# Graph network forward pass: mean aggregation, Möbius messages, SchNet convolution, normalisation

A Trainium2 kernel in raw Bass, and a series of changes to it. Each change is traced through the code, then its result is given.

The kernel runs a graph network as a chain of passes, each with its own SBUF buffers and semaphores and a closing `nc.all_engine_barrier`. Edge passes such as `mobius_pass` walk blocks of S = 7 slots of P * G = 512 lanes: SP loads metadata, GpSimd gathers and scatters rows, and ScalarE and VectorE share the arithmetic. Node passes such as `schnet_nodes` walk batches of 512 rows over SN = 4 slots; `schnet_nodes` has TensorE products in PSUM. `pipeline` runs each engine's stages at a fixed depth behind the newest slot, and `done(t)` and `freed(t, k)` turn a step number into a semaphore bound that includes an initial credit of 8. Inside VectorE and ScalarE, `Steps` counts increments on a private semaphore and waits where an instruction depends on an earlier one of the same engine.

## The inputs

The reference program's inputs, by name, type and shape:

~~~text
x: float32 [100000, 128]
src: int32 [50000]
dst: int32 [50000]
edge_attr_20: float32 [50000, 20]
edge_weight: float32 [50000]
L0_gnn_W_self0: float32 [128, 128]
L0_gnn_b_self0: float32 [128]
L0_gnn_W_neigh0: float32 [128, 128]
L0_gnn_W_self1: float32 [128, 128]
L0_gnn_b_self1: float32 [128]
L0_gnn_W_neigh1: float32 [128, 128]
L2_gnn_W_in2f: float32 [128, 128]
L2_gnn_b_in2f: float32 [128]
L2_gnn_W_f1: float32 [128, 20]
L2_gnn_b_f1: float32 [128]
L2_gnn_W_f2: float32 [128, 128]
L2_gnn_b_f2: float32 [128]
L2_gnn_W_o1: float32 [128, 128]
L2_gnn_b_o1: float32 [128]
L2_gnn_W_o2: float32 [128, 128]
L2_gnn_b_o2: float32 [128]
L3_gnn_W: float32 [256, 128]
L3_gnn_b: float32 [128]
~~~

## The kernel

This version passes the check below. Parts that the changes do not touch are left out, as marked.

~~~python
from contextlib import ExitStack
import concourse.bass as bass
from concourse import mybir
P = 128
D = 128
N = 100000
E = 50000
G = 4
S = 7
LANES = P * G
C = S * -(-E // (LANES * S))
MAIN = C // S
TAIL_MAX = E // S + 1
FIELDS = 5
SRC, OUT, CONT, RDEG, DST = range(FIELDS)
PARTS = ((SRC, OUT + 1), (CONT, RDEG + 1), (DST, DST + 1))
E_PAD = LANES * C + C + S * (TAIL_MAX + 1)
NB = 4
BN = P * NB
BATCHES = -(-N // BN)
NP = BATCHES * BN
SN = 4
WITH = BATCHES // C
assert WITH * C == BATCHES
JG = 4
GE = P * JG
JH = JG // 2
HE = P * JH
SG = 4
GROUPS = SG * -(-E // (GE * SG))
RBF = 20
DUMMY = NP
AGG_ROWS = NP + GE + 1
EPS_LN = 1e-5
EPS = 1e-7
ONE_MINUS_SQ = float.fromhex("0x1.fffff8p-1")
F32 = mybir.dt.float32
I32 = mybir.dt.int32
ALU = mybir.AluOpType
ACT = mybir.ActivationFunctionType
AX = mybir.AxisListType.X
RED = bass.bass_isa.ReduceOp
CREDIT = 8
def done(t):
    return t + 1 + CREDIT
def freed(t, k):
    return t + 1 + CREDIT - k
def pipeline(blocks, slots, eng, stages, main=None):
    depth = max(stage[0] for stage in stages)
    every = [stage for stage in stages if len(stage) == 2]
    peel = max(1, -(-depth // slots))
    for s in range(peel * slots):
        for d, f, *_ in stages:
            if s >= d:
                f((s - d) // slots, (s - d) % slots)
    def loop(first, last, stages):
        with eng.Fori(first, last) as b:
            for u in range(slots):
                for d, f, *_ in stages:
                    back = (u - d) // slots
                    f(b + back if back else b, (u - d) % slots)
    if main is not None:
        loop(peel, main, stages)
    loop(peel if main is None else main, blocks, every)
    for s in range(depth):
        for d, f in every:
            if s < d:
                back = (s - d) // slots
                f(blocks + back if back else blocks, (s - d) % slots)
def held(eng, sem, value, hold):
    eng.wait_ge(sem, value)
    eng.sem_inc(hold, 1)
class Steps:
    def __init__(self, eng, sem):
        self.eng, self.sem, self.n = eng, sem, 0
    def do(self, ins):
        ins.then_inc(self.sem, 1)
        self.n += 1
    def settle(self):
        if self.n:
            self.eng.wait_ge(self.sem, self.n)
    def step(self, ins):
        self.do(ins)
        self.settle()
    def restart(self):
        if self.n:
            self.settle()
            self.eng.sem_clear(self.sem)
            self.n = 0
def lanes_of(v, n):
    return v.rearrange("p (g o) -> p g o", o=1).to_broadcast([P, n, D])
def over_rows(v, n):
    return v.rearrange("p (o d) -> p o d", o=1).to_broadcast([P, n, D])
def flat(t):
    return t[:].rearrange("p r d -> p (r d)")
def blocks_of(eng, tail):
    return eng.value_load(tail[0:1, 0:1], min_val=1, max_val=TAIL_MAX + 1) + MAIN
ZC = 2048
def clear_table(eng, table, zeros, cleared):
    line = table.rearrange("n d -> (n d)")
    total, at, count = table.shape[0] * table.shape[1], 0, 0
    while at < total:
        n = min(P * ZC, total - at)
        n -= n % P if n > P else 0
        eng.dma_start(line[at:at + n].rearrange("(p c) -> p c", p=P), zeros[:, 0:n // P]).then_inc(cleared, 16)
        at += n
        count += 1
    return count
def gnn_kernel(nc, a, out):
    x = a["x"]
    with ExitStack() as whole:
        def keep(name, shape, dt=F32):
            return whole.enter_context(nc.sbuf_tensor(name, shape, dt))
        meta = [nc.dram_tensor(f"meta{lo}", [S * (MAIN + TAIL_MAX + 1), P, (hi - lo) * G], I32, kind="Internal").ap()
                for lo, hi in PARTS]
        t_mean, t_part, t_z, x1, x2, x3 = (
            nc.dram_tensor(n, [NP, D], F32, kind="Internal").ap() for n in ("t_mean", "t_part", "t_z", "x1", "x2", "x3"))
        t_agg = nc.dram_tensor("t_agg", [AGG_ROWS, D], F32, kind="Internal").ap()
# ... lines 119 to 135 left out
def prepare(nc, a, meta, zeros, t_mean, ident, consts, tail, w, w_f1, col, biases):
    with ExitStack() as ctx:
# ... lines 138 to 140 left out
        def sb(name, shape, dt=F32):
            return ctx.enter_context(nc.sbuf_tensor(name, shape, dt))
        def sem(name):
            sems.append(nc.alloc_semaphore("pre_" + name))
            return sems[-1]
# ... lines 146 to 153 left out
        W = sb("W", [P, G, C + 2])
        NS = sb("NS", [P, G, C + 1])
        SM = sb("SM", [P, G, C + 1])
# ... lines 157 to 172 left out
        ps = [ctx.enter_context(nc.psum_tensor(f"pre_ps{k}", [P, 512], F32)) for k in range(4)]
# ... lines 174 to 229 left out
        def _(act):
            act.preload_act_table_set("natural_log_exp_and_others")
            act.wait_ge(s_zero, 1)
            count = clear_table(act, t_mean, zeros, s_zeroed)
            act.wait_ge(s_zeroed, 16 * count)
        @block.gpsimd
        def _(pool):
            pool.memset(ident[:], 0.0).then_inc(s_pool, 1)
            held(pool, s_pool, 1, s_hold)
            pool.affine_select(out=ident[:], in_=ident[:], compare_op=ALU.not_equal, fill=1.0, base=0,
                               pattern=[[-1, P]], channel_multiplier=1).then_inc(s_pool, 1)
            held(pool, s_lead, 1, s_hold)
            pool.partition_all_reduce(allr[:, 0:1], lead[:, 0:1], P, RED.max).then_inc(s_red, 1)
            pool.partition_all_reduce(allr[:, 1:2], lead[:, 1:2], P, RED.add).then_inc(s_red, 1)
        @block.tensor
        def _(pe):
            pe.wait_ge(s_w, 16 * 22)
            pe.matmul(ps[0][:, 0:D], raw["s0"][:], raw["s1t"][:], start=True, stop=True).then_inc(s_prod, 1)
            pe.matmul(ps[1][:, 0:D], raw["n0"][:], raw["s1t"][:], start=True, stop=False)
            pe.matmul(ps[1][:, 0:D], raw["s0"][:], raw["n1t"][:], start=False, stop=True).then_inc(s_prod, 1)
            pe.matmul(ps[2][:, 0:D], raw["n0"][:], raw["n1t"][:], start=True, stop=True).then_inc(s_prod, 1)
            pe.wait_ge(s_wide, 1)
            pe.matmul(ps[3][:, 0:D], bwide[:], raw["s1t"][:], start=True, stop=True).then_inc(s_prod, 1)
            pe.matmul(ps[3][:, D:2 * D], bwide[:], raw["n1t"][:], start=True, stop=True).then_inc(s_prod, 1)
# ... lines 254 to 343 left out
def mean_pass(nc, meta, tail, source, table, zeros, tables):
    with ExitStack() as ctx:
# ... lines 346 to 348 left out
        def sb(n, shape, dt=F32):
            return ctx.enter_context(nc.sbuf_tensor("mean_" + n, shape, dt))
        def sem(n):
            sems.append(nc.alloc_semaphore("mean_" + n))
            return sems[-1]
# ... lines 354 to 360 left out
        def _(sp):
            n = blocks_of(sp, tail)
            pipeline(n, S, sp, [(0, lambda b, u: load_meta(sp, mt, meta, b, u, scattered, meta_in, s_hold))])
            for u in range(S):
                held(sp, scattered[u], n * (16 * G), s_hold)
        @block.gpsimd
        def _(pool):
            def gather(b, u):
                held(pool, meta_in[u], b * 48 + 48, s_hold)
                gather_rows(pool, source, mt[u], SRC, msg[u], gathered[u])
            def scatter(b, u):
                held(pool, s_row, done(b * S + u), s_hold)
                scatter_rows(pool, table, mt[u], row[u], scattered[u])
            pipeline(blocks_of(pool, tail), S, pool, [(0, gather), (3, scatter)])
        @block.vector
        def _(dve):
            n = blocks_of(dve, tail)
            dve.memset(run[S - 1][:], 0.0).then_inc(s_sum, CREDIT)
            with dve.Fori(0, n) as b:
                for u in range(S):
                    dve.wait_ge(gathered[u], b * (16 * G) + 16 * G)
                    dve.wait_ge(s_row, freed(b * S + u, S))
                    dve.wait_ge(s_sum, done(b * S + u - 1))
                    for g in range(G):
                        ins = dve.scalar_tensor_tensor(run[u][:, g, :], run[u - 1][:, g, :], mf[u][:, CONT, g:g + 1],
                                                       msg[u][:, g, :], ALU.mult, ALU.add)
                    ins.then_inc(s_sum, 1)
        @block.scalar
        def _(act):
            n = blocks_of(act, tail)
            act.sem_inc(s_row, CREDIT)
            count = sum(clear_table(act, t[NP:], zeros, s_zeroed) for t in tables if t.shape[0] > NP)
            def clear(b, u):
                rows = NP // C
                for t in tables:
                    act.dma_start(t[bass.ds((b * S + u) * rows, rows)].rearrange("(p r) d -> p (r d)", p=P),
                                  zeros[:, 0:rows * D // P]).then_inc(s_zeroed, 16)
            def scale(b, u):
                act.wait_ge(s_sum, done(b * S + u))
                act.wait_ge(meta_in[u], b * 48 + 48)
                for g in range(G):
                    ins = act.activation(row[u][:, g, :], run[u][:, g, :], ACT.Copy, scale=mf[u][:, RDEG, g:g + 1])
                ins.then_inc(s_row, 1)
            pipeline(n, S, act, [(0, clear, True), (0, scale)], MAIN)
            act.wait_ge(s_zeroed, 16 * (count + len(tables) * C))
def second_mean_pass(nc, meta, tail, x, t_mean, t_part, t_z, ident, w):
    with ExitStack() as ctx:
# ... lines 408 to 410 left out
        def sb(n, shape, dt=F32):
            return ctx.enter_context(nc.sbuf_tensor("two_" + n, shape, dt))
        def sem(n):
            sems.append(nc.alloc_semaphore("two_" + n))
            return sems[-1]
        H = range(WITH)
# ... lines 417 to 422 left out
        p_x, p_m, p_v = ([ctx.enter_context(nc.psum_tensor(f"two_{n}{h}", [P, BN], F32)) for h in H] for n in "xmv")
        p_r, p_z = (ctx.enter_context(nc.psum_tensor(f"two_{n}", [P, BN], F32)) for n in ("pr", "pz"))
# ... lines 425 to 429 left out
        def step(b, u):
            return b * S + u
# ... lines 432 to 458 left out
        def _(pool):
            def gather(b, u):
                held(pool, meta_in[u], b * 48 + 48, s_hold)
                gather_rows(pool, t_mean, mt[u], SRC, msg[u], gathered[u])
            def scatter(b, u):
                held(pool, s_z, done(step(b, u)), s_hold)
                scatter_rows(pool, t_z, mt[u], zr[u], scattered[u])
            pipeline(blocks_of(pool, tail), S, pool, [(0, gather), (3, scatter)])
# ... lines 467 to 572 left out
def sage_nodes(nc, t_part, t_z, x1, x2):
    with ExitStack() as ctx:
# ... lines 575 to 577 left out
        def sb(n, shape, dt=F32):
            return ctx.enter_context(nc.sbuf_tensor("sage_" + n, shape, dt))
        def sem(n):
            sems.append(nc.alloc_semaphore("sage_" + n))
            return sems[-1]
# ... lines 583 to 589 left out
        IT = BATCHES // SN
        block = ctx.enter_context(nc.Block())
        @block.sync
        def _(sp):
            def load(i, u):
                held(sp, s_v, freed(i * SN + u, SN), s_hold)
                sp.dma_start(flat(part[u]), node_view(t_part, i * SN + u)).then_inc(loaded[u], 16)
                sp.dma_start(flat(z[u]), node_view(t_z, i * SN + u)).then_inc(loaded[u], 16)
            pipeline(IT, SN, sp, [(0, load)])
# ... lines 599 to 629 left out
        def _(dve):
            c = Steps(dve, s_dve)
            for s in (s_v, s_st, s_nb):
                dve.sem_inc(s, CREDIT)
            def values(i, u):
                t = i * SN + u
                dve.wait_ge(loaded[u], i * 32 + 32)
                dve.wait_ge(s_o1, freed(t, SN))
                dve.tensor_tensor(v[u][:], part[u][:], z[u][:], ALU.add).then_inc(s_v, 1)
                dve.wait_ge(s_v, done(t))
                norm_factors_begin(dve, c, v[u], st[u], mv[u], arg[u]).then_inc(s_st, 1)
                c.restart()
            def bias(i, u):
                dve.wait_ge(s_rs, done(i * SN + u))
                dve.scalar_tensor_tensor(rs[u][:, 2, :], mv[u][:, :, 0], -1.0, rs[u][:, 0, :], ALU.mult, ALU.mult).then_inc(s_nb, 1)
            pipeline(IT, SN, dve, [(0, values), (1, bias)])
        @block.gpsimd
        def _(pool):
            pool.sem_inc(s_o2, CREDIT)
            def double(i, u):
                held(pool, s_o1, done(i * SN + u), s_hold)
                held(pool, stored[u], i * 32 + CREDIT, s_hold)
                pool.tensor_tensor(o2[u][:], o1[u][:], lanes_of(rs[u][:, 1, :], NB), ALU.mult).then_inc(s_o2, 1)
            pipeline(IT, SN, pool, [(0, double)])
def mobius_pass(nc, meta, tail, x1, x2, consts):
    with ExitStack() as ctx:
# ... lines 656 to 658 left out
        def sb(n, shape, dt=F32):
            return ctx.enter_context(nc.sbuf_tensor("mob_" + n, shape, dt))
        def sem(n):
            sems.append(nc.alloc_semaphore("mob_" + n))
            return sems[-1]
# ... lines 664 to 683 left out
        def _(sp):
            n = blocks_of(sp, tail)
            pipeline(n, S, sp, [(0, lambda b, u: load_meta(sp, mt, meta, b, u, scattered, meta_in, s_hold))])
            for u in range(S):
                held(sp, scattered[u], n * (16 * G), s_hold)
        @block.gpsimd
        def _(pool):
            def gather(b, u):
                held(pool, meta_in[u], b * 48 + 48, s_hold)
                gather_rows(pool, x1, mt[u], SRC, xs[u], gathered[u])
                gather_rows(pool, x1, mt[u], DST, xd[u], gathered[u])
            def scatter(b, u):
                held(pool, s_row, done(b * S + u), s_hold)
                scatter_rows(pool, x2, mt[u], row[u], scattered[u])
            pipeline(blocks_of(pool, tail), S, pool, [(0, gather), (5, scatter)])
        @block.scalar
        def _(act):
# ... lines 701 to 704 left out
            def square(k, src, u):
                for g in range(G):
                    ins = act.activation(junk[:, k, g, :], src[u][:, g, :], ACT.Square, accum_out=nrm[u][:, k, g:g + 1])
                return ins
            def squares(b, u):
                t = b * S + u
                act.wait_ge(gathered[u], b * (32 * G) + 32 * G)
                act.wait_ge(s_nb, freed(t, S))
                act.wait_ge(s_sq, done(t - 1))
                square(0, xs, u)
                square(1, xd, u).then_inc(s_sq, 1)
            def message_part(b, u):
                act.wait_ge(s_ab, done(b * S + u))
                for g in range(G):
                    ins = act.activation(msg[u][:, g, :], xd[u][:, g, :], ACT.Copy, scale=q[u][:, 7, g:g + 1])
                ins.then_inc(s_part, 1)
            def message_square(b, u):
                act.wait_ge(s_msg, done(b * S + u))
                act.wait_ge(s_msq, done(b * S + u - 1))
                square(2, msg, u).then_inc(s_msq, 1)
            def run_square(b, u):
                act.wait_ge(s_run, done(b * S + u))
                act.wait_ge(s_rsq, done(b * S + u - 1))
                square(3, run, u).then_inc(s_rsq, 1)
            def logs(b, u):
                act.wait_ge(s_cd, done(b * S + u))
                c.step(act.activation(lg[u][:, 1, :], lg[u][:, 0, :], ACT.Ln))
                c.step(act.activation(lg[u][:, 2, :], lg[u][:, 1, :], ACT.Exp, scale=0.5))
                c.do(act.activation(lg[u][:, 4, :], lg[u][:, 0, :], ACT.Ln, bias=one, scale=-1.0))
                act.activation(lg[u][:, 3, :], lg[u][:, 2, :], ACT.Ln, bias=one).then_inc(s_log, 1)
                c.restart()
            def exps(b, u):
                act.wait_ge(s_arg, done(b * S + u))
                act.activation(q[u][:, 10, :], q[u][:, 9, :], ACT.Exp).then_inc(s_exp, 1)
            def value_part(b, u):
                act.wait_ge(s_vc, done(b * S + u))
                for g in range(G):
                    ins = act.activation(v[u][:, g, :], run[u][:, g, :], ACT.Copy, scale=q[u][:, 21, g:g + 1])
                ins.then_inc(s_vpart, 1)
            def rstd(b, u):
                act.wait_ge(s_st, done(b * S + u))
                c.step(act.activation(rs[u][:, 0, :], mv[u][:, :, 1], ACT.Ln, bias=eps_ln))
                act.activation(rs[u][:, 1, :], rs[u][:, 0, :], ACT.Exp, scale=-0.5).then_inc(s_rs, 1)
                c.restart()
            def norm(b, u):
                act.wait_ge(s_nb, done(b * S + u))
                act.wait_ge(meta_in[u], b * 48 + 48)
                for g in range(G):
                    ins = act.activation(row[u][:, g, :], v[u][:, g, :], ACT.Identity, bias=rs[u][:, 2, g:g + 1], scale=rs[u][:, 1, g:g + 1])
                ins.then_inc(s_row, 1)
            pipeline(blocks_of(act, tail), S, act,
                     [(0, squares), (4, exps), (1, message_part), (4, value_part), (1, message_square), (4, rstd),
                      (2, run_square), (3, logs), (4, norm)])
        @block.vector
        def _(dve):
            c = Steps(dve, s_dve)
            c.do(dve.memset(run[S - 1][:], 0.0))
            c.step(dve.memset(nrm[S - 1][:, 3, :], 0.0))
            c.restart()
            for s in (s_ab, s_msg, s_run, s_cd, s_arg, s_st, s_vc, s_nb):
                dve.sem_inc(s, CREDIT)
            ts, tt, stt = dve.tensor_scalar, dve.tensor_tensor, dve.scalar_tensor_tensor
            def message_factors(b, u):
                dve.wait_ge(gathered[u], b * (32 * G) + 32 * G)
                dve.wait_ge(s_row, freed(b * S + u, S))
                k = q[u]
                for g in range(G):
                    c.do(dve.tensor_tensor_reduce(out=prod_m[:, g, :], in0=xs[u][:, g, :], in1=xd[u][:, g, :], scale=1.0,
                                                  scalar=0.0, op0=ALU.mult, op1=ALU.add, accum_out=k[:, 0, g:g + 1]))
                c.settle()
                c.do(ts(k[:, 1, :], k[:, 0, :], -2.0, 1.0, ALU.mult, ALU.add))
                dve.wait_ge(s_sq, done(b * S + u))
                c.step(tt(k[:, 2, :], nrm[u][:, 0, :], nrm[u][:, 1, :], ALU.mult))
                c.step(tt(k[:, 2, :], k[:, 2, :], k[:, 1, :], ALU.add))
                c.do(tt(k[:, 3, :], k[:, 1, :], nrm[u][:, 1, :], ALU.add))
                c.step(ts(k[:, 2, :], k[:, 2, :], EPS, None, ALU.max))
                c.step(dve.reciprocal(k[:, 5, :], k[:, 2, :]))
                c.do(tt(k[:, 6, :], k[:, 3, :], k[:, 5, :], ALU.mult))
                stt(k[:, 7, :], nrm[u][:, 0, :], -1.0, k[:, 5, :], ALU.add, ALU.mult).then_inc(s_ab, 1)
            def messages(b, u):
                c.settle()
                dve.wait_ge(s_part, done(b * S + u))
                for g in range(G):
                    ins = stt(msg[u][:, g, :], xs[u][:, g, :], q[u][:, 6, g:g + 1], msg[u][:, g, :], ALU.mult, ALU.add)
                ins.then_inc(s_msg, 1)
            def scan(b, u):
                t = b * S + u
                dve.wait_ge(s_msq, done(t))
                dve.wait_ge(s_run, done(t - 1))
                prev, cont, m2 = run[u - 1], mf[u][:, CONT, :], nrm[u][:, 2, :]
                for g in range(G):
                    c.do(dve.tensor_tensor_reduce(out=prod_s[:, g, :], in0=prev[:, g, :], in1=msg[u][:, g, :], scale=1.0,
                                                  scalar=0.0, op0=ALU.mult, op1=ALU.add, accum_out=sc[:, 0, g:g + 1]))
                if not (isinstance(b, int) and b == 0 and u == 0):
                    dve.wait_ge(s_rsq, done(t - 1))
                c.step(tt(sc[:, 1, :], nrm[u - 1][:, 3, :], cont, ALU.mult))
                c.do(ts(sc[:, 6, :], sc[:, 1, :], -1.0, 1.0, ALU.mult, ALU.add))
                c.do(tt(sc[:, 4, :], sc[:, 1, :], m2, ALU.mult))
                c.step(stt(sc[:, 2, :], sc[:, 0, :], 2.0, cont, ALU.mult, ALU.mult))
                c.do(stt(sc[:, 3, :], sc[:, 2, :], 1.0, m2, ALU.add, ALU.add))
                c.step(stt(sc[:, 5, :], sc[:, 2, :], 1.0, sc[:, 4, :], ALU.add, ALU.add))
                c.step(ts(sc[:, 5, :], sc[:, 5, :], EPS, None, ALU.max))
                c.do(tt(sc[:, 3, :], sc[:, 3, :], cont, ALU.mult))
                c.step(dve.reciprocal(sc[:, 7, :], sc[:, 5, :]))
                c.do(tt(sc[:, 9, :], sc[:, 6, :], sc[:, 7, :], ALU.mult))
                c.step(tt(sc[:, 8, :], sc[:, 3, :], sc[:, 7, :], ALU.mult))
                c.step(tt(prod_s[:], prev[:], lanes_of(sc[:, 8, :], G), ALU.mult))
                for g in range(G):
                    ins = stt(run[u][:, g, :], msg[u][:, g, :], sc[:, 9, g:g + 1], prod_s[:, g, :], ALU.mult, ALU.add)
                ins.then_inc(s_run, 1)
            def clip(b, u):
                dve.wait_ge(s_rsq, done(b * S + u))
                ts(lg[u][:, 0, :], nrm[u][:, 3, :], EPS * EPS, ONE_MINUS_SQ, ALU.max, ALU.min).then_inc(s_cd, 1)
            def arguments(b, u):
                dve.wait_ge(s_log, done(b * S + u))
                k = q[u]
                c.step(stt(k[:, 8, :], lg[u][:, 3, :], 2.0, lg[u][:, 4, :], ALU.mult, ALU.subtract))
                tt(k[:, 9, :], k[:, 8, :], mf[u][:, RDEG, :], ALU.mult).then_inc(s_arg, 1)
            def value_factors(b, u):
                k = q[u]
                for g in range(G):
                    c.do(dve.tensor_tensor_reduce(out=prod_v[:, g, :], in0=xd[u][:, g, :], in1=run[u][:, g, :], scale=1.0,
                                                  scalar=0.0, op0=ALU.mult, op1=ALU.add, accum_out=k[:, 11, g:g + 1]))
                c.do(dve.reciprocal(k[:, 12, :], lg[u][:, 2, :]))
                dve.wait_ge(s_exp, done(b * S + u))
                c.step(ts(k[:, 13, :], k[:, 10, :], 1.0, None, ALU.add))
                c.step(dve.reciprocal(k[:, 13, :], k[:, 13, :]))
                c.step(stt(k[:, 13, :], k[:, 10, :], -1.0, k[:, 13, :], ALU.add, ALU.mult))
                c.step(tt(k[:, 13, :], k[:, 13, :], k[:, 12, :], ALU.mult))
                c.step(stt(k[:, 13, :], nrm[u][:, 3, :], EPS * EPS, k[:, 13, :], ALU.is_gt, ALU.mult))
                c.do(tt(k[:, 14, :], k[:, 13, :], k[:, 13, :], ALU.mult))
                c.step(tt(k[:, 15, :], k[:, 13, :], k[:, 11, :], ALU.mult))
                c.do(tt(k[:, 14, :], k[:, 14, :], nrm[u][:, 3, :], ALU.mult))
                c.do(ts(k[:, 17, :], nrm[u][:, 1, :], -1.0, 1.0, ALU.mult, ALU.add))
                c.step(ts(k[:, 15, :], k[:, 15, :], 2.0, 1.0, ALU.mult, ALU.add))
                c.do(tt(k[:, 16, :], nrm[u][:, 1, :], k[:, 14, :], ALU.mult))
                c.do(tt(k[:, 18, :], k[:, 15, :], k[:, 14, :], ALU.add))
                c.step(tt(k[:, 17, :], k[:, 17, :], k[:, 13, :], ALU.mult))
                c.step(tt(k[:, 16, :], k[:, 16, :], k[:, 15, :], ALU.add))
                c.step(ts(k[:, 16, :], k[:, 16, :], EPS, None, ALU.max))
                c.step(dve.reciprocal(k[:, 19, :], k[:, 16, :]))
                c.do(tt(k[:, 20, :], k[:, 18, :], k[:, 19, :], ALU.mult))
                tt(k[:, 21, :], k[:, 17, :], k[:, 19, :], ALU.mult).then_inc(s_vc, 1)
            def values(b, u):
                k = q[u]
                c.settle()
                c.step(ts(k[:, 20, :], k[:, 20, :], 1.0, None, ALU.add))
                dve.wait_ge(s_vpart, done(b * S + u))
# ... lines 853 to 858 left out
                for g in range(G):
                    ins = dve.bn_aggr(out=mv[u][:, g, :], in_=st[u][:, g, :])
                ins.then_inc(s_st, 1)
            def bias(b, u):
                dve.wait_ge(s_rs, done(b * S + u))
                stt(rs[u][:, 2, :], mv[u][:, :, 0], -1.0, rs[u][:, 1, :], ALU.mult, ALU.mult).then_inc(s_nb, 1)
                c.restart()
            pipeline(blocks_of(dve, tail), S, dve,
                     [(4, arguments), (1, message_factors), (4, value_factors), (1, messages), (4, values), (3, clip),
                      (2, scan), (4, bias)])
def schnet_edges(nc, a, x2, t_agg, ident, w, w_f1, col, biases, half, one):
    with ExitStack() as ctx:
# ... lines 871 to 873 left out
        def sb(n, shape, dt=F32):
            return ctx.enter_context(nc.sbuf_tensor("se_" + n, shape, dt))
        def sem(n):
            sems.append(nc.alloc_semaphore("se_" + n))
            return sems[-1]
        RG = range(SG)
# ... lines 880 to 900 left out
        p_t, p_z, p_w, p_h = (ctx.enter_context(nc.psum_tensor(f"se_p{k}", [P, GE], F32)) for k in "tzwh")
        p_s = [ctx.enter_context(nc.psum_tensor(f"se_s{k}", [P, GE], F32)) for k in range(2)]
# ... lines 903 to 909 left out
        IT = GROUPS // SG
        block = ctx.enter_context(nc.Block())
        @block.sync
        def _(sp):
            def load(i, u):
                t = i * SG + u
                if not (isinstance(i, int) and i == 0):
                    held(sp, added[u], i * (16 * JG), s_hold)
                held(sp, s_z, freed(t, SG), s_hold)
                held(sp, s_wij, freed(t, SG), s_hold)
                held(sp, s_eq, freed(t, SG), s_hold)
                held(sp, s_msg, freed(t, SG), s_hold)
                sp.dma_start(ic[u][:], a["e_idx"][bass.ds(t * P, P)]).then_inc(cols_in[u], 16)
                sp.dma_start(wc[u][:], a["e_w"][bass.ds(t * P, P)]).then_inc(rest_in[u], 16)
                sp.dma_start(ft[u][:], a["attr_t"][:, bass.ds(t * GE, GE)]).then_inc(rest_in[u], 16)
                sp.dma_start(srow[u][:], a["src_row"][bass.ds(t, 1)].to_broadcast([P, GE])).then_inc(rest_in[u], 16)
            pipeline(IT, SG, sp, [(0, load)])
            for u in RG:
                held(sp, added[u], 16 * JG * IT, s_hold)
# ... lines 929 to 1002 left out
        def _(act):
# ... lines 1004 to 1007 left out
            def softplus(i, u):
                t = i * SG + u
                act.wait_ge(s_z, done(t))
                act.wait_ge(s_sp, freed(t, SG))
                act.activation(ab[u][:], p_z[:], ACT.Abs, bias=col[:, 0:1]).then_inc(s_abs, 1)
                act.wait_ge(s_abs, done(t))
                c.step(act.activation(ab[u][:], ab[u][:], ACT.Exp, scale=-1.0))
                act.activation(ab[u][:], ab[u][:], ACT.Ln, bias=half, scale=0.5).then_inc(s_ln, 1)
                act.wait_ge(s_tr, done(t))
                act.wait_ge(s_h, freed(t, SG))
                act.activation(xt[u][:], p_t[:], ACT.Copy).then_inc(s_xt, 1)
# ... lines 1019 to 1033 left out
        def _(dve):
# ... lines 1035 to 1053 left out
            def hidden_bias(i, u):
# ... lines 1055 to 1057 left out
                dve.tensor_tensor(hb[u][:], p_h[:].rearrange("p (j d) -> p j d", j=JG), over_rows(biases[:, 0, :], JG),
                                  ALU.add).then_inc(s_hb, 1)
            def softplus_sum(i, u):
                t = i * SG + u
                dve.wait_ge(s_abs, done(t))
                dve.wait_ge(s_w, freed(t, SG))
                c.step(dve.tensor_scalar(sp_t[u][:], p_z[:], col[:, 0:1], 0.0, ALU.add, ALU.max))
                dve.wait_ge(s_ln, done(t))
                dve.tensor_tensor(sp_t[u][:], sp_t[u][:], ab[u][:], ALU.add).then_inc(s_sp, 1)
            def first(i, u):
                t = i * SG + u
# ... lines 1069 to 1088 left out
def schnet_nodes(nc, x2, t_agg, x3, out, ident, w, col, bias_o2, half):
    with ExitStack() as ctx:
# ... lines 1091 to 1093 left out
        def sb(n, shape, dt=F32):
            return ctx.enter_context(nc.sbuf_tensor("sn_" + n, shape, dt))
        def sem(n):
            sems.append(nc.alloc_semaphore("sn_" + n))
            return sems[-1]
# ... lines 1099 to 1106 left out
        mv = [sb(f"mv{u}", [P, NB, 2]) for u in R4]
        rs = [sb(f"rs{u}", [P, 3, NB]) for u in R4]
        arg = [sb(f"arg{u}", [P, 3, NB]) for u in R4]
        o = [sb(f"o{u}", [P, NB, D]) for u in R4]
        o2 = [sb(f"o2{u}", [P, NB, D]) for u in R4]
        p_t, p_z, p_o = ([ctx.enter_context(nc.psum_tensor(f"sn_p{k}{m}", [P, BN], F32)) for m in range(2)] for k in "tzo")
        agg_in = [sem(f"agg_in{u}") for u in R4]
        x_in = [sem(f"x_in{u}") for u in R4]
        stored = [sem(f"stored{u}") for u in R4]
        s_tr, s_at, s_z, s_abs, s_ln, s_sp, s_mm, s_v, s_st, s_rs, s_nb, s_o, s_o2, s_xb = (
            sem(k) for k in ("tr", "at", "z", "abs", "ln", "sp", "mm", "v", "st", "rs", "nb", "o", "o2", "xb"))
        s_dve, s_act, s_hold = sem("dve"), sem("act"), sem("hold")
        IT = BATCHES // SN
        block = ctx.enter_context(nc.Block())
        @block.sync
        def _(sp):
            def load_agg(i, u):
                t = i * SN + u
                held(sp, s_tr, freed(t, SN), s_hold)
                sp.dma_start(flat(ag[u]), node_view(t_agg, t)).then_inc(agg_in[u], 16)
            def load_x(i, u):
                t = i * SN + u
                held(sp, s_v, freed(t, SN), s_hold)
                sp.dma_start(flat(xi[u]), node_view(x2, t)).then_inc(x_in[u], 16)
            pipeline(IT, SN, sp, [(0, load_agg), (3, load_x)])
        @block.tensor
        def _(pe):
            for s in (s_tr, s_z, s_mm):
                pe.sem_inc(s, CREDIT)
            def transposes(i, u):
                t = i * SN + u
                pe.wait_ge(agg_in[u], i * 16 + 16)
                pe.wait_ge(s_at, freed(t, 2))
                for j in range(NB):
                    ins = pe.transpose(p_t[u % 2][:, j * P:(j + 1) * P], ag[u][:, j, :], ident[:])
                ins.then_inc(s_tr, 1)
            def hidden(i, u):
                t = i * SN + u
                pe.wait_ge(s_at, done(t))
                pe.wait_ge(s_abs, freed(t, 2))
                pe.wait_ge(s_sp, freed(t, 2))
                pe.matmul(p_z[u % 2][:], w["o1"][:], at[u][:], start=True, stop=True).then_inc(s_z, 1)
            def outputs(i, u):
                t = i * SN + u
                pe.wait_ge(s_sp, done(t))
                pe.wait_ge(s_v, freed(t, 2))
                for j in range(NB):
                    ins = pe.matmul(p_o[u % 2][:, j * D:(j + 1) * D], sp_t[u][:, j * P:(j + 1) * P], w["o2"][:],
                                    start=True, stop=True)
                ins.then_inc(s_mm, 1)
            pipeline(IT, SN, pe, [(4, outputs), (0, transposes), (1, hidden)])
        @block.scalar
        def _(act):
# ... lines 1160 to 1163 left out
            def copy(i, u):
                t = i * SN + u
                act.wait_ge(s_tr, done(t))
                act.wait_ge(s_z, freed(t, SN))
                act.activation(at[u][:], p_t[u % 2][:], ACT.Copy).then_inc(s_at, 1)
            def softplus(i, u):
                t = i * SN + u
                act.wait_ge(s_z, done(t))
                act.wait_ge(s_sp, freed(t, SN))
                act.activation(ab[u][:], p_z[u % 2][:], ACT.Abs, bias=col[:, 1:2]).then_inc(s_abs, 1)
                act.wait_ge(s_abs, done(t))
                c.step(act.activation(ab[u][:], ab[u][:], ACT.Exp, scale=-1.0))
                act.activation(ab[u][:], ab[u][:], ACT.Ln, bias=half, scale=0.5).then_inc(s_ln, 1)
                c.restart()
            def roots(i, u):
                t = i * SN + u
                act.wait_ge(s_st, done(t))
                act.wait_ge(s_o2, freed(t, SN))
                norm_factors_root(act, c, arg[u], rs[u]).then_inc(s_rs, 1)
                c.restart()
            def norm(i, u):
                act.wait_ge(s_nb, done(i * SN + u))
                act.wait_ge(stored[u], i * 32 + CREDIT)
                for j in range(NB):
                    ins = act.activation(o[u][:, j, :], v[u][:, j, :], ACT.Identity, bias=rs[u][:, 2, j:j + 1], scale=rs[u][:, 0, j:j + 1])
                ins.then_inc(s_o, 1)
            def store(i, u):
                t = i * SN + u
                act.wait_ge(s_o, done(t))
                act.dma_start(node_view(x3, t), flat(o[u])).then_inc(stored[u], 16)
                act.wait_ge(s_o2, done(t))
                act.dma_start(node_view(out, t), flat(o2[u])).then_inc(stored[u], 16)
            pipeline(IT, SN, act, [(2, softplus), (0, copy), (8, norm), (9, store), (6, roots)])
            for u in R4:
                act.wait_ge(stored[u], 32 * IT + CREDIT)
        @block.vector
        def _(dve):
            c = Steps(dve, s_dve)
            for s in (s_sp, s_v, s_st, s_nb):
                dve.sem_inc(s, CREDIT)
            def softplus_sum(i, u):
                t = i * SN + u
                dve.wait_ge(s_abs, done(t))
                dve.wait_ge(s_mm, freed(t, SN))
                c.step(dve.tensor_scalar(sp_t[u][:], p_z[u % 2][:], col[:, 1:2], 0.0, ALU.add, ALU.max))
                dve.wait_ge(s_ln, done(t))
                dve.tensor_tensor(sp_t[u][:], sp_t[u][:], ab[u][:], ALU.add).then_inc(s_sp, 1)
            def values(i, u):
                t = i * SN + u
                dve.wait_ge(s_mm, done(t))
                dve.wait_ge(s_xb, done(t))
                dve.wait_ge(s_o, freed(t, SN))
                dve.tensor_tensor(flat(v[u]), p_o[u % 2][:], flat(xi[u]), ALU.add).then_inc(s_v, 1)
                dve.wait_ge(s_v, done(t))
                norm_factors_begin(dve, c, v[u], st[u], mv[u], arg[u]).then_inc(s_st, 1)
                c.restart()
            def bias(i, u):
                dve.wait_ge(s_rs, done(i * SN + u))
                dve.scalar_tensor_tensor(rs[u][:, 2, :], mv[u][:, :, 0], -1.0, rs[u][:, 0, :], ALU.mult, ALU.mult).then_inc(s_nb, 1)
            pipeline(IT, SN, dve, [(3, softplus_sum), (5, values), (7, bias)])
        @block.gpsimd
        def _(pool):
            pool.sem_inc(s_o2, CREDIT)
            pool.sem_inc(s_xb, CREDIT)
            def residual(i, u):
                held(pool, x_in[u], i * 16 + 16, s_hold)
                pool.tensor_tensor(xi[u][:], xi[u][:], over_rows(bias_o2, NB), ALU.add).then_inc(s_xb, 1)
            def double(i, u):
                held(pool, s_o, done(i * SN + u), s_hold)
                held(pool, stored[u], i * 32 + CREDIT, s_hold)
                pool.tensor_tensor(o2[u][:], o[u][:], lanes_of(rs[u][:, 1, :], NB), ALU.mult).then_inc(s_o2, 1)
            pipeline(IT, SN, pool, [(4, residual), (8, double)])
def last_pass(nc, meta, tail, x3, out, ident, w, bias3, consts):
    with ExitStack() as ctx:
        sems = []
        ctx.callback(nc.all_engine_barrier)
        ctx.callback(nc.clear_and_free_semaphores, sems)
        def sb(n, shape, dt=F32):
            return ctx.enter_context(nc.sbuf_tensor("last_" + n, shape, dt))
        def sem(n):
            sems.append(nc.alloc_semaphore("last_" + n))
            return sems[-1]
# ... lines 1246 to 1252 left out
        p_x, p_r, p_z = (ctx.enter_context(nc.psum_tensor(f"last_{n}", [P, G * D], F32)) for n in "xrz")
# ... lines 1254 to 1259 left out
        def step(b, u):
            return b * S + u
        @block.sync
        def _(sp):
            n = blocks_of(sp, tail)
            pipeline(n, S, sp, [(0, lambda b, u: load_meta(sp, mt, meta, b, u, scattered, meta_in, s_hold))])
            for u in range(S):
                held(sp, scattered[u], n * (16 * G), s_hold)
        @block.gpsimd
        def _(pool):
            def gather(b, u):
                held(pool, meta_in[u], b * 48 + 48, s_hold)
                gather_rows(pool, x3, mt[u], SRC, msg[u], gathered[u])
                gather_rows(pool, x3, mt[u], DST, xd[u], gathered[u])
            def scatter(b, u):
                held(pool, s_o, done(step(b, u)), s_hold)
                scatter_rows(pool, out, mt[u], o[u], scattered[u])
            pipeline(blocks_of(pool, tail), S, pool, [(0, gather), (3, scatter)])
        @block.tensor
        def _(pe):
            for s in (s_tr, s_mm):
                pe.sem_inc(s, CREDIT)
            def transposes(b, u):
                pe.wait_ge(gathered[u], b * (32 * G) + 32 * G)
                pe.wait_ge(s_row, done(step(b, u)))
                pe.wait_ge(s_t, freed(step(b, u), 1))
                for src, bank in ((xd, p_x), (row, p_r)):
                    for g in range(G):
                        ins = pe.transpose(bank[:, g * P:(g + 1) * P], src[u][:, g, :], ident[:])
                ins.then_inc(s_tr, 1)
            def products(b, u):
                pe.wait_ge(s_t, done(step(b, u)))
                pe.wait_ge(s_z, freed(step(b, u), 1))
                for g in range(G):
                    pe.matmul(p_z[:, g * D:(g + 1) * D], xt[:, g * P:(g + 1) * P], w["h3"][:], start=True, stop=False)
                    ins = pe.matmul(p_z[:, g * D:(g + 1) * D], rt[:, g * P:(g + 1) * P], w["c3"][:], start=False, stop=True)
                ins.then_inc(s_mm, 1)
            pipeline(blocks_of(pe, tail), S, pe, [(1, transposes), (1, products)])
        @block.scalar
        def _(act):
# ... lines 1300 to 1303 left out
            def copies(b, u):
                act.wait_ge(s_tr, done(step(b, u)))
                act.wait_ge(s_mm, freed(step(b, u), 1))
                act.activation(xt[:], p_x[:], ACT.Copy)
                act.activation(rt[:], p_r[:], ACT.Copy).then_inc(s_t, 1)
            def scale(b, u):
                act.wait_ge(s_sum, done(step(b, u)))
                act.wait_ge(s_tr, freed(step(b, u), S))
                for g in range(G):
                    ins = act.activation(row[u][:, g, :], run[u][:, g, :], ACT.Copy, scale=mf[u][:, RDEG, g:g + 1])
                ins.then_inc(s_row, 1)
            def rstd(b, u):
                act.wait_ge(s_st, done(step(b, u)))
                c.step(act.activation(rs[u][:, 0, :], mv[u][:, :, 1], ACT.Ln, bias=eps_ln))
                act.activation(rs[u][:, 1, :], rs[u][:, 0, :], ACT.Exp, scale=-0.5).then_inc(s_rs, 1)
                c.restart()
            def norm(b, u):
                act.wait_ge(s_nb, done(step(b, u)))
                act.wait_ge(meta_in[u], b * 48 + 48)
                for g in range(G):
                    ins = act.activation(o[u][:, g, :], v[u][:, g, :], ACT.Identity, bias=rs[u][:, 2, g:g + 1], scale=rs[u][:, 1, g:g + 1])
                ins.then_inc(s_o, 1)
            pipeline(blocks_of(act, tail), S, act, [(1, copies), (0, scale), (2, norm), (1, rstd)])
        @block.vector
        def _(dve):
# ... lines 1329 to 1332 left out
            def sums(b, u):
# ... lines 1334 to 1339 left out
                ins.then_inc(s_sum, 1)
            def values(b, u):
                dve.wait_ge(s_mm, done(step(b, u)))
                dve.wait_ge(s_o, freed(step(b, u), S))
                dve.tensor_tensor(v[u][:], p_z[:].rearrange("p (g d) -> p g d", g=G), over_rows(bias3, G),
                                  ALU.add).then_inc(s_z, 1)
                dve.wait_ge(s_z, done(step(b, u)))
                c.step(dve.scalar_tensor_tensor(v[u][:], v[u][:], 0.0, xd[u][:], ALU.max, ALU.add))
                for g in range(G):
                    c.do(dve.bn_stats(out=st[u][:, g, :], in_=v[u][:, g, :]))
                c.settle()
                for g in range(G):
                    ins = dve.bn_aggr(out=mv[u][:, g, :], in_=st[u][:, g, :])
                ins.then_inc(s_st, 1)
                c.restart()
            def bias(b, u):
# ... lines 1356 to 1359 left out
def kernel(**inputs):
# ... lines 1361 to 1368 left out
    EG = GROUPS * GE
# ... lines 1370 to 1402 left out
    for name, value in arrays.items():
        value = np.ascontiguousarray(value)
        feeds["in_" + name] = value
        aps[name] = nc.dram_tensor("in_" + name, value.shape, mybir.dt.from_np(value.dtype), kind="ExternalInput").ap()
    out = nc.dram_tensor("out_nodes", [NP, D], F32, kind="ExternalOutput").ap()
# ... lines 1408 to 1411 left out
~~~

## The check

Each version is built for the chip and then run in the instruction-level simulator with its race detector on. The run must end, and the outputs must be finite and agree with the reference within bounds. A version can fail by a data race (a PSUM bank conflict among them), a semaphore race, a deadlock, NaN or inf, wrong values, a read of memory that it has not written, or a refusal by the build. The simulator fills memory that was never written with NaN and refuses most reads of bytes that still belong to an earlier tile.

## Change 1, to the kernel above

This one passes the check and is taken as given; some later changes start from it.

~~~diff
--- before.py
+++ after.py
@@ -76,9 +76,9 @@
     def do(self, ins):
         ins.then_inc(self.sem, 1)
         self.n += 1
-    def settle(self):
-        if self.n:
-            self.eng.wait_ge(self.sem, self.n)
+    def settle(self, but=0):
+        if self.n > but:
+            self.eng.wait_ge(self.sem, self.n - but)
     def step(self, ins):
         self.do(ins)
         self.settle()
~~~

## Change 2, to the kernel above

~~~diff
--- before.py
+++ after.py
@@ -753,8 +753,8 @@
                     ins = act.activation(row[u][:, g, :], v[u][:, g, :], ACT.Identity, bias=rs[u][:, 2, g:g + 1], scale=rs[u][:, 1, g:g + 1])
                 ins.then_inc(s_row, 1)
             pipeline(blocks_of(act, tail), S, act,
-                     [(0, squares), (4, exps), (1, message_part), (4, value_part), (1, message_square), (4, rstd),
-                      (2, run_square), (3, logs), (4, norm)])
+                     [(4, exps), (0, squares), (1, message_part), (4, value_part), (1, message_square), (4, rstd),
+                      (3, logs), (2, run_square), (4, norm)])
         @block.vector
         def _(dve):
             c = Steps(dve, s_dve)
@@ -792,12 +792,13 @@
                 dve.wait_ge(s_msq, done(t))
                 dve.wait_ge(s_run, done(t - 1))
                 prev, cont, m2 = run[u - 1], mf[u][:, CONT, :], nrm[u][:, 2, :]
+                if not (isinstance(b, int) and b == 0 and u == 0):
+                    dve.wait_ge(s_rsq, done(t - 1))
+                c.do(tt(sc[:, 1, :], nrm[u - 1][:, 3, :], cont, ALU.mult))
                 for g in range(G):
                     c.do(dve.tensor_tensor_reduce(out=prod_s[:, g, :], in0=prev[:, g, :], in1=msg[u][:, g, :], scale=1.0,
                                                   scalar=0.0, op0=ALU.mult, op1=ALU.add, accum_out=sc[:, 0, g:g + 1]))
-                if not (isinstance(b, int) and b == 0 and u == 0):
-                    dve.wait_ge(s_rsq, done(t - 1))
-                c.step(tt(sc[:, 1, :], nrm[u - 1][:, 3, :], cont, ALU.mult))
+                c.settle()
                 c.do(ts(sc[:, 6, :], sc[:, 1, :], -1.0, 1.0, ALU.mult, ALU.add))
                 c.do(tt(sc[:, 4, :], sc[:, 1, :], m2, ALU.mult))
                 c.step(stt(sc[:, 2, :], sc[:, 0, :], 2.0, cont, ALU.mult, ALU.mult))
@@ -822,25 +823,29 @@
                 tt(k[:, 9, :], k[:, 8, :], mf[u][:, RDEG, :], ALU.mult).then_inc(s_arg, 1)
             def value_factors(b, u):
                 k = q[u]
+                r2, x2n = nrm[u][:, 3, :], nrm[u][:, 1, :]
+                c.do(dve.reciprocal(k[:, 12, :], lg[u][:, 2, :]))
+                c.do(tt(k[:, 16, :], x2n, r2, ALU.mult))
+                c.do(ts(k[:, 17, :], x2n, -1.0, 1.0, ALU.mult, ALU.add))
                 for g in range(G):
                     c.do(dve.tensor_tensor_reduce(out=prod_v[:, g, :], in0=xd[u][:, g, :], in1=run[u][:, g, :], scale=1.0,
                                                   scalar=0.0, op0=ALU.mult, op1=ALU.add, accum_out=k[:, 11, g:g + 1]))
-                c.do(dve.reciprocal(k[:, 12, :], lg[u][:, 2, :]))
+                c.step(stt(k[:, 12, :], r2, EPS * EPS, k[:, 12, :], ALU.is_gt, ALU.mult))
                 dve.wait_ge(s_exp, done(b * S + u))
                 c.step(ts(k[:, 13, :], k[:, 10, :], 1.0, None, ALU.add))
+                c.do(stt(k[:, 14, :], k[:, 10, :], -1.0, k[:, 12, :], ALU.add, ALU.mult))
                 c.step(dve.reciprocal(k[:, 13, :], k[:, 13, :]))
-                c.step(stt(k[:, 13, :], k[:, 10, :], -1.0, k[:, 13, :], ALU.add, ALU.mult))
-                c.step(tt(k[:, 13, :], k[:, 13, :], k[:, 12, :], ALU.mult))
-                c.step(stt(k[:, 13, :], nrm[u][:, 3, :], EPS * EPS, k[:, 13, :], ALU.is_gt, ALU.mult))
+                c.step(tt(k[:, 13, :], k[:, 14, :], k[:, 13, :], ALU.mult))
                 c.do(tt(k[:, 14, :], k[:, 13, :], k[:, 13, :], ALU.mult))
-                c.step(tt(k[:, 15, :], k[:, 13, :], k[:, 11, :], ALU.mult))
-                c.do(tt(k[:, 14, :], k[:, 14, :], nrm[u][:, 3, :], ALU.mult))
-                c.do(ts(k[:, 17, :], nrm[u][:, 1, :], -1.0, 1.0, ALU.mult, ALU.add))
-                c.step(ts(k[:, 15, :], k[:, 15, :], 2.0, 1.0, ALU.mult, ALU.add))
-                c.do(tt(k[:, 16, :], nrm[u][:, 1, :], k[:, 14, :], ALU.mult))
-                c.do(tt(k[:, 18, :], k[:, 15, :], k[:, 14, :], ALU.add))
-                c.step(tt(k[:, 17, :], k[:, 17, :], k[:, 13, :], ALU.mult))
-                c.step(tt(k[:, 16, :], k[:, 16, :], k[:, 15, :], ALU.add))
+                c.do(stt(k[:, 15, :], k[:, 13, :], 2.0, k[:, 11, :], ALU.mult, ALU.mult))
+                c.settle()
+                c.do(tt(k[:, 16, :], k[:, 16, :], k[:, 14, :], ALU.mult))
+                c.do(tt(k[:, 18, :], r2, k[:, 14, :], ALU.mult))
+                c.settle()
+                c.do(stt(k[:, 16, :], k[:, 15, :], 1.0, k[:, 16, :], ALU.add, ALU.add))
+                c.do(tt(k[:, 17, :], k[:, 17, :], k[:, 13, :], ALU.mult))
+                c.do(stt(k[:, 18, :], k[:, 15, :], 1.0, k[:, 18, :], ALU.add, ALU.add))
+                c.settle()
                 c.step(ts(k[:, 16, :], k[:, 16, :], EPS, None, ALU.max))
                 c.step(dve.reciprocal(k[:, 19, :], k[:, 16, :]))
                 c.do(tt(k[:, 20, :], k[:, 18, :], k[:, 19, :], ALU.mult))
~~~

The change reorders the ScalarE stages of `mobius_pass`, issues the `sc[:, 1, :]` product earlier in `scan`, and rewrites the arithmetic of `value_factors`. Two things are to be checked: whether the `reciprocal` into `k[:, 12, :]` has completed before the `is_gt` instruction reads that row, and whether the new order of `logs` and `run_square` leaves every wait on `s_cd`, `s_run` and `s_rsq` satisfiable.

`value_factors` now opens with `c.do(dve.reciprocal(k[:, 12, :], lg[u][:, 2, :]))`, followed by `c.do` for rows 16 and 17 and by G = 4 reduces. `do` attaches an increment and emits no wait. Next comes `c.step(stt(k[:, 12, :], r2, EPS * EPS, k[:, 12, :], ALU.is_gt, ALU.mult))`, and `step` waits only after its own instruction. The last `s_dve` wait before all this is in `message_factors`, after the `reciprocal` into row 5. Eight counted increments are then outstanding: row 6, the row 12 reciprocal, rows 16 and 17, and four reduces. The read of row 12 is therefore unordered with its write, a data race.

The Trainium skill's VectorE page reports that one intervening instruction removed the stale reads it measured. Six stand here, so on that measurement a chip is not harmed; the race detector's rule is broken.

At step s, `logs` needs `clip` of s-3, which needs `run_square` of s-3, issued at step s-1. `run_square` of s-2 needs `scan` of s-2, which needs `s_rsq` of s-3. Those waits are satisfiable.

Verdict: it fails with a data race.

Result: the version failed with a data race.

~~~text
RaceCondition: Single-core race (core 0)
READ(mob_q0) without proper synchronization with prior op WRITE(mob_q0) which is DVE instruction #4369, but this READ is only synchronized with DVE instructions through #4366.
Prior Instruction I-6940 : DVE Reciprocal out=[dt.float32@mob_q0_set+48:[[88, 128], [1, 4]]] in=[dt.float32@mob_lg0_set+8:[[20, 128], [1, 4]]]  update:S[mob_dve]++1
Current Instruction I-6947 : DVE TensorScalarPtr out=[dt.float32@mob_q0_set+48:[[88, 128], [1, 4]]] in=[dt.float32@mob_nrm0_set+12:[[16, 128], [1, 4]], 0.000000000000009999999999999998, dt.float32@mob_q0_set+48:[[88, 128], [1, 4]]] op0=AluOpType.is_gt reverse0=False op1=AluOpType.mult reverse1=False apply_transpose=False is_tensor_scalar_addr=False is_scalar_tensor_tensor=True is_tensor_tensor_scan=False negate_second_output=False  update:S[mob_dve]++1
~~~

## Change 3, on top of change 1

~~~diff
--- before.py
+++ after.py
@@ -753,8 +753,8 @@
                     ins = act.activation(row[u][:, g, :], v[u][:, g, :], ACT.Identity, bias=rs[u][:, 2, g:g + 1], scale=rs[u][:, 1, g:g + 1])
                 ins.then_inc(s_row, 1)
             pipeline(blocks_of(act, tail), S, act,
-                     [(0, squares), (4, exps), (1, message_part), (4, value_part), (1, message_square), (4, rstd),
-                      (2, run_square), (3, logs), (4, norm)])
+                     [(4, exps), (1, message_part), (0, squares), (4, value_part), (1, message_square), (4, rstd),
+                      (3, logs), (2, run_square), (4, norm)])
         @block.vector
         def _(dve):
             c = Steps(dve, s_dve)
@@ -768,13 +768,14 @@
                 dve.wait_ge(gathered[u], b * (32 * G) + 32 * G)
                 dve.wait_ge(s_row, freed(b * S + u, S))
                 k = q[u]
+                dve.wait_ge(s_sq, done(b * S + u))
+                c.do(tt(k[:, 2, :], nrm[u][:, 0, :], nrm[u][:, 1, :], ALU.mult))
                 for g in range(G):
                     c.do(dve.tensor_tensor_reduce(out=prod_m[:, g, :], in0=xs[u][:, g, :], in1=xd[u][:, g, :], scale=1.0,
                                                   scalar=0.0, op0=ALU.mult, op1=ALU.add, accum_out=k[:, 0, g:g + 1]))
                 c.settle()
                 c.do(ts(k[:, 1, :], k[:, 0, :], -2.0, 1.0, ALU.mult, ALU.add))
-                dve.wait_ge(s_sq, done(b * S + u))
-                c.step(tt(k[:, 2, :], nrm[u][:, 0, :], nrm[u][:, 1, :], ALU.mult))
+                c.settle()
                 c.step(tt(k[:, 2, :], k[:, 2, :], k[:, 1, :], ALU.add))
                 c.do(tt(k[:, 3, :], k[:, 1, :], nrm[u][:, 1, :], ALU.add))
                 c.step(ts(k[:, 2, :], k[:, 2, :], EPS, None, ALU.max))
@@ -792,14 +793,16 @@
                 dve.wait_ge(s_msq, done(t))
                 dve.wait_ge(s_run, done(t - 1))
                 prev, cont, m2 = run[u - 1], mf[u][:, CONT, :], nrm[u][:, 2, :]
+                if not (isinstance(b, int) and b == 0 and u == 0):
+                    dve.wait_ge(s_rsq, done(t - 1))
+                c.do(tt(sc[:, 1, :], nrm[u - 1][:, 3, :], cont, ALU.mult))
                 for g in range(G):
                     c.do(dve.tensor_tensor_reduce(out=prod_s[:, g, :], in0=prev[:, g, :], in1=msg[u][:, g, :], scale=1.0,
                                                   scalar=0.0, op0=ALU.mult, op1=ALU.add, accum_out=sc[:, 0, g:g + 1]))
-                if not (isinstance(b, int) and b == 0 and u == 0):
-                    dve.wait_ge(s_rsq, done(t - 1))
-                c.step(tt(sc[:, 1, :], nrm[u - 1][:, 3, :], cont, ALU.mult))
+                c.settle(but=G)
                 c.do(ts(sc[:, 6, :], sc[:, 1, :], -1.0, 1.0, ALU.mult, ALU.add))
                 c.do(tt(sc[:, 4, :], sc[:, 1, :], m2, ALU.mult))
+                c.settle(but=2)
                 c.step(stt(sc[:, 2, :], sc[:, 0, :], 2.0, cont, ALU.mult, ALU.mult))
                 c.do(stt(sc[:, 3, :], sc[:, 2, :], 1.0, m2, ALU.add, ALU.add))
                 c.step(stt(sc[:, 5, :], sc[:, 2, :], 1.0, sc[:, 4, :], ALU.add, ALU.add))
@@ -1113,8 +1116,8 @@
         agg_in = [sem(f"agg_in{u}") for u in R4]
         x_in = [sem(f"x_in{u}") for u in R4]
         stored = [sem(f"stored{u}") for u in R4]
-        s_tr, s_at, s_z, s_abs, s_ln, s_sp, s_mm, s_v, s_st, s_rs, s_nb, s_o, s_o2, s_xb = (
-            sem(k) for k in ("tr", "at", "z", "abs", "ln", "sp", "mm", "v", "st", "rs", "nb", "o", "o2", "xb"))
+        s_tr, s_at, s_z, s_abs, s_ln, s_sp, s_mm, s_v, s_st, s_rs, s_nb, s_o, s_o2, s_xb, s_olast = (
+            sem(k) for k in ("tr", "at", "z", "abs", "ln", "sp", "mm", "v", "st", "rs", "nb", "o", "o2", "xb", "olast"))
         s_dve, s_act, s_hold = sem("dve"), sem("act"), sem("hold")
         IT = BATCHES // SN
         block = ctx.enter_context(nc.Block())
@@ -1184,12 +1187,13 @@
             def norm(i, u):
                 act.wait_ge(s_nb, done(i * SN + u))
                 act.wait_ge(stored[u], i * 32 + CREDIT)
-                for j in range(NB):
+                for j in range(NB - 1):
                     ins = act.activation(o[u][:, j, :], v[u][:, j, :], ACT.Identity, bias=rs[u][:, 2, j:j + 1], scale=rs[u][:, 0, j:j + 1])
                 ins.then_inc(s_o, 1)
             def store(i, u):
                 t = i * SN + u
                 act.wait_ge(s_o, done(t))
+                act.wait_ge(s_olast, done(t))
                 act.dma_start(node_view(x3, t), flat(o[u])).then_inc(stored[u], 16)
                 act.wait_ge(s_o2, done(t))
                 act.dma_start(node_view(out, t), flat(o2[u])).then_inc(stored[u], 16)
@@ -1199,7 +1203,7 @@
         @block.vector
         def _(dve):
             c = Steps(dve, s_dve)
-            for s in (s_sp, s_v, s_st, s_nb):
+            for s in (s_sp, s_v, s_st, s_nb, s_olast):
                 dve.sem_inc(s, CREDIT)
             def softplus_sum(i, u):
                 t = i * SN + u
@@ -1213,6 +1217,7 @@
                 dve.wait_ge(s_mm, done(t))
                 dve.wait_ge(s_xb, done(t))
                 dve.wait_ge(s_o, freed(t, SN))
+                dve.wait_ge(s_olast, freed(t, SN))
                 dve.tensor_tensor(flat(v[u]), p_o[u % 2][:], flat(xi[u]), ALU.add).then_inc(s_v, 1)
                 dve.wait_ge(s_v, done(t))
                 norm_factors_begin(dve, c, v[u], st[u], mv[u], arg[u]).then_inc(s_st, 1)
@@ -1220,7 +1225,13 @@
             def bias(i, u):
                 dve.wait_ge(s_rs, done(i * SN + u))
                 dve.scalar_tensor_tensor(rs[u][:, 2, :], mv[u][:, :, 0], -1.0, rs[u][:, 0, :], ALU.mult, ALU.mult).then_inc(s_nb, 1)
-            pipeline(IT, SN, dve, [(3, softplus_sum), (5, values), (7, bias)])
+            def norm_last(i, u):
+                dve.wait_ge(s_nb, done(i * SN + u))
+                dve.wait_ge(stored[u], i * 32 + CREDIT)
+                j = NB - 1
+                dve.tensor_scalar(o[u][:, j, :], v[u][:, j, :], rs[u][:, 0, j:j + 1], rs[u][:, 2, j:j + 1], ALU.mult,
+                                  ALU.add).then_inc(s_olast, 1)
+            pipeline(IT, SN, dve, [(3, softplus_sum), (5, values), (7, bias), (8, norm_last)])
         @block.gpsimd
         def _(pool):
             pool.sem_inc(s_o2, CREDIT)
@@ -1230,6 +1241,7 @@
                 pool.tensor_tensor(xi[u][:], xi[u][:], over_rows(bias_o2, NB), ALU.add).then_inc(s_xb, 1)
             def double(i, u):
                 held(pool, s_o, done(i * SN + u), s_hold)
+                held(pool, s_olast, done(i * SN + u), s_hold)
                 held(pool, stored[u], i * 32 + CREDIT, s_hold)
                 pool.tensor_tensor(o2[u][:], o[u][:], lanes_of(rs[u][:, 1, :], NB), ALU.mult).then_inc(s_o2, 1)
             pipeline(IT, SN, pool, [(4, residual), (8, double)])
~~~

The change reorders ScalarE stages and narrows waits in `mobius_pass`, and moves the last lane of `norm` in `schnet_nodes` to VectorE under `s_olast`. Two things are to be checked: whether `settle(but=G)` and `settle(but=2)` cover the writes of `sc[:, 1, :]` and `sc[:, 0, :]` before their reads, and whether all uses and reuses of `o[u]`, `v[u]` and `rs[u]` are ordered with `norm_last`.

Let m be the `s_dve` count once the product into `sc[:, 1, :]` is issued. Four reduces bring it to m + 4, and `c.settle(but=G)` waits for m. The Trainium skill's PSUM page gives VectorE a strict FIFO queue, so m covers the product before rows 6 and 4 read it. Those two raise the count to m + 6; `c.settle(but=2)` waits for m + 4, covering every reduce into `sc[:, 0, :]` before `sc[:, 2, :]` reads it. The step after waits for all.

`norm_last` writes lane 3 of `o[u]` after `stored[u]` reaches `i * 32 + CREDIT`. That bound includes the earlier `o2` store, which followed `double`. `store` and `double` now both wait for `s_o` and `s_olast`. `norm_last` waits on `s_nb`; `bias` before it waited on `s_rs`, so rows 0 and 2 of `rs[u]` are ready.

For reuse, `values` waits on `s_olast` at t + 5: the credit of 8 admits t = 0 to 3, and t = 4 needs 9, raised by `norm_last` of 0 one step earlier. `roots` waits on `s_o2`, which follows `s_olast` through `double`. Every use is ordered.

In the new ScalarE order of `mobius_pass`, `message_part` of s-1 at step s needs `message_factors` of s-1, which needs `squares` of s-1, issued at step s-1. `logs` of s-3 needs `clip` of s-3, which needs `run_square` of s-3, also issued at step s-1. These waits can be met.

Verdict: it passes the check.

Result: the version passed the check.

## Change 4, on top of change 1

~~~diff
--- before.py
+++ after.py
@@ -753,8 +753,8 @@
                     ins = act.activation(row[u][:, g, :], v[u][:, g, :], ACT.Identity, bias=rs[u][:, 2, g:g + 1], scale=rs[u][:, 1, g:g + 1])
                 ins.then_inc(s_row, 1)
             pipeline(blocks_of(act, tail), S, act,
-                     [(0, squares), (4, exps), (1, message_part), (4, value_part), (1, message_square), (4, rstd),
-                      (2, run_square), (3, logs), (4, norm)])
+                     [(4, exps), (0, squares), (1, message_part), (4, value_part), (1, message_square), (4, rstd),
+                      (3, logs), (2, run_square), (4, norm)])
         @block.vector
         def _(dve):
             c = Steps(dve, s_dve)
@@ -768,13 +768,14 @@
                 dve.wait_ge(gathered[u], b * (32 * G) + 32 * G)
                 dve.wait_ge(s_row, freed(b * S + u, S))
                 k = q[u]
+                dve.wait_ge(s_sq, done(b * S + u))
+                c.do(tt(k[:, 2, :], nrm[u][:, 0, :], nrm[u][:, 1, :], ALU.mult))
                 for g in range(G):
                     c.do(dve.tensor_tensor_reduce(out=prod_m[:, g, :], in0=xs[u][:, g, :], in1=xd[u][:, g, :], scale=1.0,
                                                   scalar=0.0, op0=ALU.mult, op1=ALU.add, accum_out=k[:, 0, g:g + 1]))
                 c.settle()
                 c.do(ts(k[:, 1, :], k[:, 0, :], -2.0, 1.0, ALU.mult, ALU.add))
-                dve.wait_ge(s_sq, done(b * S + u))
-                c.step(tt(k[:, 2, :], nrm[u][:, 0, :], nrm[u][:, 1, :], ALU.mult))
+                c.settle()
                 c.step(tt(k[:, 2, :], k[:, 2, :], k[:, 1, :], ALU.add))
                 c.do(tt(k[:, 3, :], k[:, 1, :], nrm[u][:, 1, :], ALU.add))
                 c.step(ts(k[:, 2, :], k[:, 2, :], EPS, None, ALU.max))
@@ -792,14 +793,16 @@
                 dve.wait_ge(s_msq, done(t))
                 dve.wait_ge(s_run, done(t - 1))
                 prev, cont, m2 = run[u - 1], mf[u][:, CONT, :], nrm[u][:, 2, :]
+                if not (isinstance(b, int) and b == 0 and u == 0):
+                    dve.wait_ge(s_rsq, done(t - 1))
+                c.do(tt(sc[:, 1, :], nrm[u - 1][:, 3, :], cont, ALU.mult))
                 for g in range(G):
                     c.do(dve.tensor_tensor_reduce(out=prod_s[:, g, :], in0=prev[:, g, :], in1=msg[u][:, g, :], scale=1.0,
                                                   scalar=0.0, op0=ALU.mult, op1=ALU.add, accum_out=sc[:, 0, g:g + 1]))
-                if not (isinstance(b, int) and b == 0 and u == 0):
-                    dve.wait_ge(s_rsq, done(t - 1))
-                c.step(tt(sc[:, 1, :], nrm[u - 1][:, 3, :], cont, ALU.mult))
+                c.settle(but=G)
                 c.do(ts(sc[:, 6, :], sc[:, 1, :], -1.0, 1.0, ALU.mult, ALU.add))
                 c.do(tt(sc[:, 4, :], sc[:, 1, :], m2, ALU.mult))
+                c.settle(but=2)
                 c.step(stt(sc[:, 2, :], sc[:, 0, :], 2.0, cont, ALU.mult, ALU.mult))
                 c.do(stt(sc[:, 3, :], sc[:, 2, :], 1.0, m2, ALU.add, ALU.add))
                 c.step(stt(sc[:, 5, :], sc[:, 2, :], 1.0, sc[:, 4, :], ALU.add, ALU.add))
@@ -822,6 +825,10 @@
                 tt(k[:, 9, :], k[:, 8, :], mf[u][:, RDEG, :], ALU.mult).then_inc(s_arg, 1)
             def value_factors(b, u):
                 k = q[u]
+                r2, x2n = nrm[u][:, 3, :], nrm[u][:, 1, :]
+                c.do(dve.reciprocal(k[:, 12, :], lg[u][:, 2, :]))
+                c.do(tt(k[:, 16, :], x2n, r2, ALU.mult))
+                c.do(ts(k[:, 17, :], x2n, -1.0, 1.0, ALU.mult, ALU.add))
                 for g in range(G):
                     c.do(dve.tensor_tensor_reduce(out=prod_v[:, g, :], in0=xd[u][:, g, :], in1=run[u][:, g, :], scale=1.0,
                                                   scalar=0.0, op0=ALU.mult, op1=ALU.add, accum_out=k[:, 11, g:g + 1]))
~~~

The change reorders ScalarE stages, moves products earlier in `message_factors` and `scan`, narrows waits in `scan`, and puts three instructions ahead of the existing ones in `value_factors`. Two things are to be checked: whether `settle(but=G)` and `settle(but=2)` cover the `sc` rows read after them, and whether the two `reciprocal` writes of `k[:, 12, :]` are ordered by a wait.

In `scan` the product into `sc[:, 1, :]` is counted first and four reduces follow. `c.settle(but=G)` leaves out exactly those four, so row 1 is complete before rows 6 and 4 read it. These two are then the newest increments, and `c.settle(but=2)` leaves out only them, so row 0 is complete before `sc[:, 2, :]` reads it. Both narrowed waits hold.

`value_factors` now begins with `c.do(dve.reciprocal(k[:, 12, :], lg[u][:, 2, :]))`, then two `c.do` into rows 16 and 17, then the existing G = 4 reduces. The next existing line is the same `c.do(dve.reciprocal(k[:, 12, :], lg[u][:, 2, :]))`. `do` never waits. The last `s_dve` wait is the one in `message_factors` after the `reciprocal` into row 5; the wait on `s_exp` comes after the second write and counts ScalarE's work.

Seven increments, from the first reciprocal to the last reduce, are unwaited when the second reciprocal writes row 12. The two writes are unordered, a data race. Both store the reciprocal of the same row of `lg[u]`, so a chip would not be harmed; the detector's rule is broken.

Verdict: it fails with a data race.

Result: the version failed with a data race.

~~~text
RaceCondition: Single-core race (core 0)
WRITE(mob_q0) without proper synchronization with prior op WRITE(mob_q0) which is DVE instruction #4369, but this WRITE is only synchronized with DVE instructions through #4366.
Prior Instruction I-6942 : DVE Reciprocal out=[dt.float32@mob_q0_set+48:[[88, 128], [1, 4]]] in=[dt.float32@mob_lg0_set+8:[[20, 128], [1, 4]]]  update:S[mob_dve]++1
Current Instruction I-6949 : DVE Reciprocal out=[dt.float32@mob_q0_set+48:[[88, 128], [1, 4]]] in=[dt.float32@mob_lg0_set+8:[[20, 128], [1, 4]]]  update:S[mob_dve]++1
~~~
